# A change to a kernel

A Trainium2 kernel in raw Bass. Each change is traced through the code before it is run; then its result is given, and at the end why.

## The inputs

From the reference program:

~~~python
kernel_name = 'mk_lm_tower_d2_tok_ids512_r4_d7c9fa'
~~~

The reference program's inputs, by name, type and shape:

~~~text
x: int32 [8, 512]
L0_tok_W: float32 [128, 8000]
L0_tok_b: float32 [128]
L0_attn_ln_g: float32 [128]
L0_attn_ln_b: float32 [128]
L0_attn_wq: float32 [128, 128]
L0_attn_bq: float32 [128]
L0_attn_wk: float32 [128, 128]
L0_attn_bk: float32 [128]
L0_attn_wv: float32 [128, 128]
L0_attn_bv: float32 [128]
L0_attn_wo: float32 [128, 128]
L0_attn_bo: float32 [128]
L0_ffn_gate_w: float32 [8, 128]
L0_ffn_w1: float32 [8, 384, 128]
L0_ffn_w3: float32 [8, 384, 128]
L0_ffn_w2: float32 [8, 128, 384]
L0_ffn_sw1: float32 [768, 128]
L0_ffn_sw3: float32 [768, 128]
L0_ffn_sw2: float32 [128, 768]
L1_attn_mu_r: float32 [128]
L1_attn_mu_k: float32 [128]
L1_attn_mu_v: float32 [128]
L1_attn_mu_w: float32 [128]
L1_attn_Wr: float32 [128, 128]
L1_attn_Wk: float32 [128, 128]
L1_attn_Wv: float32 [128, 128]
L1_attn_Wg: float32 [128, 128]
L1_attn_Ww: float32 [128, 128]
L1_attn_decay_A: float32 [128]
L1_attn_decay_B: float32 [128]
L1_attn_decay_base: float32 [128]
L1_attn_u: float32 [8, 16]
L1_attn_gn_w: float32 [128]
L1_attn_gn_b: float32 [128]
L1_attn_Wout: float32 [128, 128]
L1_ffn_Wr: float32 [128, 8]
L1_ffn_W1: float32 [8, 128, 512]
L1_ffn_b1: float32 [8, 512]
L1_ffn_W2: float32 [8, 512, 128]
L1_ffn_b2: float32 [8, 128]
~~~

## The kernel

This version passes the check below. Parts that the changes do not touch are left out, as marked.

~~~python
import concourse.bass as bass
from concourse import mybir
from contextlib import ExitStack
class Chain:
    def __init__(self, eng, sem):
        self.eng, self.sem, self.base, self.n = eng, sem, 0, 0
    def step(self, ins):
        ins.then_inc(self.sem, 1)
        self.n += 1
    def wait(self, apart=None):
        self.eng.wait_ge(self.sem, self.base + self.n)
        if apart is not None:
            self.eng.nop().then_inc(apart, 1)
    def link(self, ins, apart=None):
        self.step(ins)
        self.wait(apart)
# ... lines 17 to 22 left out
def wait(eng, sem, value):
    if not (isinstance(value, int) and value <= 0):
        eng.wait_ge(sem, value)
def turns(eng, n, body, last=False):
# ... lines 27 to 31 left out
def lm_tower(nc, t, out, upto=3):
# ... lines 33 to 35 left out
    P = 128
# ... lines 37 to 44 left out
    FT = t["f1"].shape[2] // P
# ... lines 46 to 55 left out
    NG = NH // GH
    ctx = ExitStack()
    with ctx:
# ... lines 59 to 67 left out
        bank = ctx.enter_context(nc.psum_tensor("bank", [P, 8, 512], fp32))
        h = sb("h", [P, NT, D])
        ident = sb("ident", [P, P])
# ... lines 71 to 81 left out
        yT = sb("yT", [P, T])
# ... lines 83 to 91 left out
        vec = sb("vec", [P, 8])
# ... lines 93 to 156 left out
        same_e, before = sb("same_e", [P, P]), sb("before", [P, P])
# ... lines 158 to 221 left out
        s_s1, s_max, s_m = sem("s_s1"), sem("s_max"), sem("s_m")
        s_mrow, s_qm = sem("s_mrow"), sem("s_qm")
# ... lines 224 to 270 left out
        CONSTS = [(vec[:, :], t["vec"]), (ident[:, :], t["ident"]), (wq[:, :], t["wq"]), (wk[:, :], t["wk"]),
# ... lines 272 to 289 left out
        NQ = GH * TQ
        NU1, NU2 = NG * NQ, NG * TQ * 2
        EARLY = 4
        block = ctx.enter_context(nc.Block())
        @block.sync
        def _(sp):
# ... lines 296 to 310 left out
            def load_rows(i, par):
                g = 2 * i + par
                wait(sp, s_tr, TQ * (g - 1))
# ... lines 314 to 345 left out
            def load(i):
                for par in range(2):
                    wait(sp, s_fo, 4 * i + 2 * par - 2)
# ... lines 349 to 358 left out
        def _(pool):
# ... lines 360 to 418 left out
            def turn(b, bg, par):
                for e in range(DK):
                    if e == 1 and not (isinstance(b, int) and b == B - 1):
                        token_rstd(b + 1)
                    pool.wait_ge(s_vbc, DK * b + e + 1)
                    wait(pool, s_scan, DK * b + e - 1)
                    pool.tensor_tensor(kv[:, e % 2, :], k1[:, par, :], v_all[:, e % 2, :], ALU.mult).then_inc(s_kv, 1)
                    if e:
                        add_directions(b, e - 1)
                    elif bg is not None:
                        add_directions(bg, DK - 1)
                    if e == 7 and bg is not None:
                        group_rstd(bg)
            def add_directions(b, e):
                pool.wait_ge(s_scan, DK * b + e + 1)
                wait(pool, s_term, DK * b + e - 1)
# ... lines 435 to 454 left out
            def gather(i, m):
                n = 4 * i + m
                pool.wait_ge(s_lists, 1)
                wait(pool, s_xt, n - 1)
                if not (isinstance(n, int) and n < 4):
                    pool.nop().then_inc(s_apart_pool, 1)
                    pool.wait_ge(s_scatter[m % 2], 16 * TQ * (2 * i + m // 2 - 1))
                pool.nop().then_inc(s_apart_pool, 1)
                pool.tensor_copy(now_id[:, m, :], list_id[:, ds(n * TQ, TQ)]).then_inc(s_now, 1)
                pool.wait_ge(s_now, n + 1)
                pool.nop().then_inc(s_apart_pool, 1)
                for q in range(TQ):
                    pool.indirect_dma_start(
                        out=picked[:, m % 2, q, :], out_offset=None, in_=y_rows,
                        in_offset=bass.IndirectOffsetOnAxis(ap=now_id[:, m, q:q + 1], axis=0),
                        bounds_check=B * T - 1, oob_is_err=False).then_inc(s_gather[m % 2], 16)
            def scatter(i, m):
                n = 4 * i + m
                if m % 2 == 0:
                    for half in range(2):
                        wait(pool, s_scatter[half], 16 * TQ * (2 * i + m // 2))
                        pool.nop().then_inc(s_apart_pool, 1)
                pool.wait_ge(s_wy, n + 1)
                pool.nop().then_inc(s_apart_pool, 1)
                for q in range(TQ):
                    pool.indirect_dma_start(
                        out=out_flat, out_offset=bass.IndirectOffsetOnAxis(ap=now_id[:, m % 4, q:q + 1], axis=0),
                        in_=out_rows[:, m % 2, q, :], in_offset=None, bounds_check=B * T - 1,
                        compute_op=ALU.add).then_inc(s_scatter[m % 2], 16)
            for par in range(2):
                pool.wait_ge(s_ystore[par], 16 * B // 2)
            pool.wait_ge(s_out, 16)
            def experts(i):
                for m in range(4):
                    gather(i, m)
                    if not (isinstance(i, int) and m < 2):
                        scatter(i, m - 2)
            turns(pool, NE // 2, experts)
            scatter(NE // 2, -2)
            scatter(NE // 2, -1)
            phase_end(pool, 5)
        @block.scalar
        def _(act_e):
            act_e.wait_ge(*consts_in)
            def turn(by, bx, par):
                for u in range(NU2):
                    if by is not None:
                        exponentials(by, u)
# ... lines 503 to 512 stand in the diff
                            rows_of_heads(bx, 1 - par, u - 2)
                if by is not None:
                    contexts_out(by, 1)
            def exponentials(b, u):
                a = u // 2
                act_e.wait_ge(s_s2, NU2 * b + u + 1)
                if a >= 2:
                    act_e.wait_ge(s_av, 8 * b + a - 1)
                s = 4 + 2 * (u % 2)
                nc.scalar.activation(probs[:, u % 4, :, :], bank[:, s:s + 2, :], ACT.Exp,
                                     scale=SCALE).then_inc(s_exp, 1)
            def contexts_out(b, g):
                act_e.wait_ge(s_av, 8 * b + 4 * g + 4)
                nc.scalar.activation(ctx_raw[:, g, :], bank[:, 1, :], ACT.Copy).then_inc(s_ctx, 1)
            def rows_of_heads(b, par, p):
                wait(act_e, s_qm, 4 * b)
                act_e.wait_ge(s_rep, 8 * b + 2 * p + 1)
                nc.scalar.activation(q_rows[:, p, :], bank[:, 2, :], ACT.Copy).then_inc(s_repc, 1)
                act_e.wait_ge(s_rep, 8 * b + 2 * p + 2)
                nc.scalar.activation(k_rows[:, par, p, :], bank[:, 3, :], ACT.Identity,
                                     bias=vec[:, 4:5]).then_inc(s_repc, 1)
            turn(None, 0, 1)
            with act_e.Fori(0, B // 2 - 1) as i:
                turn(2 * i, 2 * i + 1, 0)
                turn(2 * i + 1, 2 * i + 2, 1)
            turn(B - 2, B - 1, 0)
            turn(B - 1, None, 1)
            phase_end(act_e, 0)
            if upto < 1:
                return
            act_e.wait_ge(s_weights0, 16 * len(WEIGHTS0))
            for b in range(B):
                act_e.wait_ge(s_byt, b + 1)
                nc.scalar.activation(yT_all[:, b * T:(b + 1) * T], bank[:, 2 + b % 2, :], ACT.Copy).then_inc(s_bytc, 1)
            act_e.wait_ge(s_logc, 1)
            nc.scalar.activation(score[:, :, :], score[:, :, :], ACT.Exp).then_inc(s_escore, 1)
            def shared(b0, b1):
                with act_e.Fori(b0, b1) as b:
                    for n in range(SHT):
                        act_e.wait_ge(s_gu, SHT * b + n + 1)
                        if n >= 2:
                            act_e.wait_ge(s_actv, SHT * b + n - 1)
                        nc.scalar.activation(gated[:, n % 2, :], bank[:, 2 + 2 * (n % 2), :],
                                             ACT.Silu).then_inc(s_silu, 1)
            def tiles(i):
                for m in range(8):
                    n = 8 * i + m
                    act_e.wait_ge(s_eup, n + 1)
                    wait(act_e, s_eact, n - 1)
# ... lines 562 to 584 left out
            def turn(b, bx, par):
                for e in range(DK):
                    if b is not None:
                        act_e.wait_ge(s_vb, DK * b + e + 1)
                        wait(act_e, s_kv, DK * b + e - 1)
                        nc.scalar.activation(v_all[:, e % 2, :], bank[:, 1 + e % 2, :], ACT.Copy).then_inc(s_vbc, 1)
                    if bx is not None and e in READY:
                        READY[e](bx, 1 - par)
            def neighbours(b, par):
                act_e.wait_ge(s_cyt, b + 1)
                nc.scalar.activation(yT[:, :], bank[:, 6, :], ACT.Copy).then_inc(s_cytc, 1)
                act_e.wait_ge(s_cytc, b + 1)
                for s, shift in enumerate((0, 1, -1, 2)):
                    r = slice(32 * s, 32 * s + 32)
                    for o, i, n in ((max(shift, 0), max(-shift, 0), T - abs(shift)),
                                    (0 if shift > 0 else T + shift, T - shift if shift > 0 else 0, abs(shift))):
                        if n:
                            last = nc.scalar.activation(x_star[r, o:o + n], yT[r, i:i + n], ACT.Copy)
# ... lines 603 to 609 left out
            def decay_of(b, par):
                act_e.wait_ge(s_w, 3 * b + 1)
                nc.scalar.activation(decay[:, par, :], decay[:, par, :], ACT.Exp, scale=vec1[:, 5:6],
                                     bias=vec1[:, 6:7]).then_inc(s_w, 1)
# ... lines 614 to 647 left out
            nc.scalar.activation(prob[:, :], prob[:, :], ACT.Exp, bias=neg_top[:, :],
                                 accum_out=part_sum[:, :]).then_inc(s_pexp, 1)
            phase_end(act_e, 4)
            def experts(i):
                for m in range(4):
                    n, x = 4 * i + m, m // 2
                    act_e.wait_ge(s_xt, n + 1)
                    nc.scalar.activation(pickedT[:, m % 2, :], bank[:, m % 2, :], ACT.Copy).then_inc(s_xtc, 1)
                    for k in range(FT):
                        act_e.wait_ge(s_up, FT * n + k + 1)
                        act_e.nop().then_inc(s_apart_act, 1)
                        nc.scalar.activation(act[:, FT * (m % 2) + k, :], bank[:, 2 + k, :], ACT.Gelu,
                                             bias=fb1[:, ds(i * 2 * FT + x * FT + k, 1)]).then_inc(s_gelu, 1)
            turns(act_e, NE // 2, experts)
            phase_end(act_e, 5)
        @block.vector
        def _(dve):
            ch = Chain(dve, s_dve)
            v = nc.vector
            dve.wait_ge(*consts_in)
            v.tensor_copy(ident_r[:, :], ident[:, :]).then_inc(s_setup, 1)
            v.tensor_copy(spread[:, :, :], spread_f[:, :, :]).then_inc(s_setup, 1)
            v.memset(ones_row[:, :], 1.0).then_inc(s_setup, 1)
            v.memset(max_cols[:, :, :, :].bitcast(fp32), 0.0).then_inc(s_setup, 1)
            ch.link(v.memset(v_tok[:, :, :, :], 0.0))
            v.memset(v_tok[:, :, :, :].rearrange("p a q (h c) -> p (a q h) c", c=32)[:, :, DK:DK + 1],
                     1.0).then_inc(s_setup, 1)
            def embedded(b):
                tiles_b = range(TQ * b, TQ * (b + 1))
                hb = h[:, TQ * b:TQ * (b + 1), :]
                dve.wait_ge(s_emb[b], 16 * TQ)
                ch.link(v.tensor_tensor(hb, hb, tok_b[:, None, :].broadcast_to([P, TQ, D]), ALU.add))
                for j in tiles_b:
                    last = v.bn_stats(stats[:, j, :], h[:, j, :])
                ch.link(last)
                for j in tiles_b:
                    last = v.bn_aggr(mv[:, j, :], stats[:, j, :])
                ch.link(last)
                c = slice(TQ * b, TQ * (b + 1))
                v.tensor_scalar(var_eps[:, c], mv[:, c, 1], EPS, None, ALU.add).then_inc(s_var, 1)
            def inner_variance(b):
                c = slice(TQ * b, TQ * (b + 1))
                dve.wait_ge(s_rstd, b + 1)
                ch.link(v.tensor_tensor(var_eps[:, c], rstd[:, c], rstd[:, c], ALU.mult))
                ch.link(v.tensor_tensor(var_eps[:, c], var_eps[:, c], mv[:, c, 1], ALU.mult))
                v.tensor_scalar(var_eps[:, c], var_eps[:, c], EPS, None, ALU.add).then_inc(s_var2, 1)
            def both_norms(b):
# ... lines 695 to 701 stand in the diff
                def finish(f):
                    if by is not None:
                        f(by)
                ready(heads_in, 1 - par)
                ready(maxes, range(0, 16))
                ready(max_parts, 0)
                ready(maxes, range(16, 18))
                ready(add_max_rows, 1 - par, 0)
                ready(maxes, range(18, 20))
                ready(add_max_rows, 1 - par, 1)
                ready(maxes, range(20, 24))
                finish(reciprocals)
                ready(maxes, range(24, 28))
# ... lines 715 to 729 stand in the diff
                                       ALU.add, ALU.subtract).then_inc(s_split, 1)
                dve.wait_ge(s_qkv, 3 * b + 2)
                ch.link(v.scalar_tensor_tensor(k_full[:, :], bank[:, 3, :], vec[:, 3:4], pe[:, :],
                                               ALU.add, ALU.add))
                ch.link(v.tensor_copy(part[:, 2, :], k_full[:, :]))
                v.tensor_tensor(part[:, 3, :], k_full[:, :], part[:, 2, :].bitcast(fp32),
                                ALU.subtract).then_inc(s_split, 1)
                dve.wait_ge(s_qkv, 3 * b + 3)
                v.tensor_tensor(v_tok[:, par, :, :].rearrange("p q (h c) -> p q h c", c=32)[:, :, :, 0:DK],
                                bank[:, 0, :].rearrange("p (q h d) -> p q h d", q=TQ, h=NH),
                                bv[:, :].rearrange("p (h d) -> p h d", h=NH)[:, None, :, :]
                                .broadcast_to([P, TQ, NH, DK]), ALU.add).then_inc(s_v, 1)
            def maxes(b, units):
                for m in units:
                    h4, qt = (m % NQ) // TQ, m % TQ
                    dve.wait_ge(s_s1, NU1 * b + m + 1)
                    v.tensor_reduce(neg_max[:, m // NQ, qt, h4:h4 + 1], bank[:, 2 + m % 2, :], AX, ALU.max,
                                    negate=True).then_inc(s_max, 1)
            def max_parts(b, g):
                dve.wait_ge(s_max, NU1 * b + NQ * (g + 1))
                hi = [max_cols[:, 2 * g + pp, :, :].rearrange("p q (a c) -> p q a c", a=2)[:, :, :, 3 * DK]
                      for pp in range(2)]
                lo = [max_cols[:, 2 * g + pp, :, :].rearrange("p q (a c) -> p q a c", a=2)[:, :, :, 3 * DK + 1]
                      for pp in range(2)]
                for pp in range(2):
                    last = v.tensor_copy(hi[pp], neg_max[:, g, :, 2 * pp:2 * pp + 2])
                ch.link(last)
                for pp in range(2):
                    last = v.tensor_tensor(lo[pp], neg_max[:, g, :, 2 * pp:2 * pp + 2], hi[pp].bitcast(fp32),
                                           ALU.subtract)
                last.then_inc(s_m, 1)
            def add_max_rows(b, par, p):
                dve.wait_ge(s_mrow, 4 * b + p + 1)
                v.tensor_tensor(qm_rows[:, par, p, :], q_rows[:, p, :].bitcast(fp32), bank[:, 0, :],
                                ALU.add).then_inc(s_qm, 1)
            def reciprocals(b):
                dve.wait_ge(s_sum, b + 1)
                ch.link(v.reciprocal(recip[:, :], bank[:, 1, 0:NG * TQ * GH]))
                v.tensor_copy(recip_cols[:, :, :, :].rearrange("p g q (a c) -> p (g q a) c", a=GH),
                              recip[:, :, None].broadcast_to([P, NG * TQ * GH, 32])).then_inc(s_rec, 1)
            def divide(b):
                for g in range(NG):
                    dve.wait_ge(s_bc, 2 * b + g + 1)
                    v.tensor_tensor(ctx_n[:, g, :], ctx_raw[:, g, :], bank[:, 1 - g, :], ALU.mult).then_inc(s_cn, 1)
            def add_output(b):
                dve.wait_ge(s_o, b + 1)
                hb = h[:, ds(b * TQ, TQ), :]
                ch.link(v.tensor_tensor(hb, hb, bank[:, 1, :].rearrange("p (q d) -> p q d", q=TQ), ALU.add))
# ... lines 778 to 791 stand in the diff
            phase_end(dve, 0)
            if upto < 1:
                return
            dve.wait_ge(s_weights0, 16 * len(WEIGHTS0))
            dve.wait_ge(s_routing, 16 * len(ROUTING))
            def row(a, j):
                return a[:, ds(j, 1), :].rearrange("p a d -> p (a d)")
            def statistics(b, signal):
                for j in range(b * TQ, (b + 1) * TQ):
                    last = v.bn_stats(stats[:, j, :], h[:, j, :])
                ch.link(last)
                for j in range(b * TQ, (b + 1) * TQ):
                    last = v.bn_aggr(mv[:, j, :], stats[:, j, :])
                ch.link(last)
                c = slice(b * TQ, (b + 1) * TQ)
                v.tensor_scalar(var_eps[:, c], mv[:, c, 1], EPS, None, ALU.add).then_inc(signal, 1)
            def normalise_b(b):
                dve.wait_ge(s_brstd, b + 1)
                for j in range(b * TQ, (b + 1) * TQ):
                    last = v.tensor_scalar(y_all[:, j, :], h[:, j, :], mv[:, j, 0:1], rstd[:, j:j + 1],
                                           ALU.subtract, ALU.mult)
                last.then_inc(s_by, 1)
            for b in range(B):
                statistics(b, s_bvar)
                if b:
                    normalise_b(b - 1)
            normalise_b(B - 1)
            wide = [P, NT, NE]
            dve.wait_ge(s_logit, 1)
            ch.link(v.tensor_copy(logit[:, :, :], bank[:, 1, 0:NT * NE].rearrange("p (j e) -> p j e", e=NE)))
            ch.link(v.tensor_reduce(top[:, :], logit[:, :, :], AX, ALU.max))
            v.tensor_tensor(score[:, :, :], logit[:, :, :], top[:, :, None].broadcast_to(wide),
                            ALU.subtract).then_inc(s_logc, 1)
            dve.wait_ge(s_escore, 1)
            ch.link(v.tensor_reduce(top[:, :], score[:, :, :], AX, ALU.add))
            ch.link(v.reciprocal(top[:, :], top[:, :]))
            ch.link(v.tensor_tensor(score[:, :, :], score[:, :, :], top[:, :, None].broadcast_to(wide), ALU.mult))
            pairs = [P, NT, NE, NE]
            other, own = score[:, :, None, :].broadcast_to(pairs), score[:, :, :, None].broadcast_to(pairs)
            v.tensor_tensor(better[:, :, :, :], other, own, ALU.is_gt)
            ch.link(v.tensor_tensor(tied[:, :, :, :], other, own, ALU.is_equal))
            ch.link(v.tensor_tensor(tied[:, :, :, :], tied[:, :, :, :], tri[:, None, :, :].broadcast_to(pairs),
                                    ALU.mult))
            ch.link(v.tensor_tensor(better[:, :, :, :].rearrange("p q e f -> p (q e f)"),
                                    better[:, :, :, :].rearrange("p q e f -> p (q e f)"),
                                    tied[:, :, :, :].rearrange("p q e f -> p (q e f)"), ALU.add))
            ch.link(v.tensor_reduce(rank_e[:, :, :], better[:, :, :, :], AX, ALU.add))
# ... lines 839 to 880 left out
            def shared(b):
# ... lines 882 to 889 left out
                ch.wait()
# ... lines 891 to 902 left out
            def rows_out(i, k):
                par = k % 2
                dve.wait_ge(s_edown, TQ * (2 * i + k + 1))
                wait(dve, s_estore[par], 16 * i)
# ... lines 907 to 943 left out
            def turn(b, bx, bg, par):
                for e in range(DK):
                    if b is not None:
                        scans(b, par, e)
                        if e:
                            terms(b, e - 1)
                        elif bg is not None:
                            terms(bg, DK - 1)
                    if bg is not None and e in FINISH:
                        FINISH[e](bg, 1 - par)
                    if bx is not None and e in READY:
                        READY[e](bx, 1 - par)
            def scans(b, par, e):
# ... lines 957 to 959 left out
                wait(dve, s_both, DK * b + e - 1)
# ... lines 961 to 964 left out
            def terms(b, e):
                dve.wait_ge(s_both, DK * b + e + 1)
                dve.wait_ge(s_kb, DK * b + e + 1)
                wait(dve, s_acc, DK * b + e - 1)
# ... lines 969 to 1015 left out
            def mix(*inputs):
                def part_of(b, par):
                    dve.wait_ge(s_star, b + 1)
                    for m in inputs:
                        v.scalar_tensor_tensor(mixed[:, m, :], x_star[:, :], keep_mu[:, m:m + 1], yT[:, :],
# ... lines 1021 to 1095 left out
            ch.wait()
# ... lines 1097 to 1119 left out
            ch.step(v.tensor_copy(slot_hi[:, :], slot_i[:, :]))
            ch.link(v.tensor_copy(w_a[:, :], comb1[:, :]))
            ch.link(v.tensor_tensor(w_rest[:, :], comb1[:, :], w_a[:, :], ALU.subtract))
            ch.link(v.tensor_copy(w_b[:, :], w_rest[:, :]))
            ch.link(v.tensor_tensor(w_c[:, :], w_rest[:, :], w_b[:, :], ALU.subtract))
            wide = [P, 2 * P, SH]
            ch.link(v.tensor_tensor(in_hi[:, :, :], slot_hi[:, :, None].broadcast_to(wide),
                                    count_up[:, None, 0:SH].broadcast_to(wide), ALU.is_equal))
            v.tensor_scalar(entry[:, :, 0, :], in_hi[:, :, :], row_no[:, :], None, ALU.mult)
            for n, a in enumerate((tile_no, w_a, w_b, w_c)):
                last = v.tensor_tensor(entry[:, :, 1 + n, :], in_hi[:, :, :], a[:, :, None].broadcast_to(wide),
                                       ALU.mult)
            last.then_inc(s_entry, 1)
            by_chunk = slot_lo[:, :].rearrange("p (k c) -> p k c", c=NC)
            def one_hots(c, par):
                wait(dve, s_hotc, 2 * NE * (c - 1))
                v.tensor_tensor(onehot[:, par, :, :], by_chunk[:, :, ds(c, 1)].broadcast_to([P, 2 * NE, P]),
                                count_up[:, None, :].broadcast_to([P, 2 * NE, P]),
                                ALU.is_equal).then_inc(s_hot, 1)
            def two_chunks(i):
                for par in range(2):
                    one_hots(2 * i + par, par)
            turns(dve, NC // 2, two_chunks)
            dve.wait_ge(s_hotc, 2 * NE * NC)
            ch.link(v.tensor_copy(list_raw[:, :, :, :].rearrange("p e a s -> p (e a s)"),
                                  bank[:, 2, 0:NE * 5 * SH]))
            ch.link(v.scalar_tensor_tensor(list_f[:, :, :], list_raw[:, :, 1, :], float(P), list_raw[:, :, 0, :],
                                           ALU.mult, ALU.add))
            ch.step(v.tensor_copy(list_id[:, :].rearrange("p (e s) -> p e s", e=NE), list_f[:, :, :]))
            ch.link(v.tensor_tensor(list_w[:, :, :], list_raw[:, :, 2, :], list_raw[:, :, 3, :], ALU.add))
            ch.link(v.tensor_tensor(list_w[:, :, :], list_w[:, :, :], list_raw[:, :, 4, :], ALU.add))
            dve.nop().then_inc(s_lists, 1)
            phase_end(dve, 4)
            lw = list_w[:, :, :].rearrange("p e s -> p (e s)")
            def experts(i):
                for m in range(4):
                    n = 4 * i + m
                    dve.wait_ge(s_fo, n + 1)
                    wait(dve, s_scatter[m % 2], 16 * TQ * (2 * i + m // 2))
                    for q in range(TQ):
                        last = v.tensor_scalar(out_rows[:, m % 2, q, :], bank[:, 6 + m % 2, q * P:(q + 1) * P],
                                               lw[:, ds(n * TQ + q, 1)], None, ALU.mult)
                    last.then_inc(s_wy, 1)
            turns(dve, NE // 2, experts)
            phase_end(dve, 5)
        @block.tensor
        def _(te):
# ... lines 1167 to 1173 stand in the diff
                            scores2(by, par, u)
# ... lines 1175 to 1187 stand in the diff
                if by is not None:
                    contexts(by, par, 7)
                if bx is not None:
                    max_rows(bx, None, 1)
                    scores1(bx, 1 - par, range(20, 24))
                if by is not None:
                    sums(by)
                if bx is not None:
                    scores2(bx, 1 - par, 0)
                    scores1(bx, 1 - par, range(24, 28))
                if by is not None:
                    broadcast_recips(by, bx)
                if bx is not None:
                    scores2(bx, 1 - par, 1)
# ... lines 1202 to 1207 stand in the diff
                    scores2(bx, 1 - par, 3)
# ... lines 1209 to 1223 stand in the diff
                last.then_inc(s_qkv, 1)
            def rows_of_heads(b, p):
                for to_k in range(2):
                    n = 2 * p + to_k
                    te.wait_ge(s_split, 2 * b + 1 + to_k)
                    if n >= 2:
                        te.wait_ge(s_repc, 8 * b + n - 1)
                    for lo in range(2):
                        last = mm(bank[:, 2 + to_k, :], spread[:, 2 * to_k + lo, p * P:(p + 1) * P],
                                  part[:, 2 * to_k + lo, :], start=(lo == 0), stop=(lo == 1))
                    last.then_inc(s_rep, 1)
            def scores1(b, par, units):
                for m in units:
                    g, h4, qt = m // NQ, (m % NQ) // TQ, m % TQ
                    if m == 0:
                        te.wait_ge(s_repc, 8 * b + 8)
                    if m >= 2:
                        te.wait_ge(s_max, NU1 * b + m - 1)
                    p, r = 2 * g + h4 // 2, 64 * (h4 % 2)
                    mm(bank[:, 2 + m % 2, :], q_rows[r:r + 64, p, qt * P:(qt + 1) * P],
                       k_rows[r:r + 64, par, p, :], start=True, stop=True).then_inc(s_s1, 1)
            def max_rows(b, by, p):
                te.wait_ge(s_m, 2 * b + p // 2 + 1)
                if p == 0:
                    te.wait_ge(s_v, b + 1)
                elif p == 2 and by is not None:
                    te.wait_ge(s_cn, 2 * by + 2)
                else:
                    te.wait_ge(s_qm, 4 * b + p)
                for q in range(TQ):
                    last = mm(bank[:, 0, q * P:(q + 1) * P], max_cols[:, p, q, :], ident_r[:, :],
                              start=True, stop=True)
                last.then_inc(s_mrow, 1)
            def scores2(b, par, u):
                g, kt, pp = u // 8, (u % 8) // 2, u % 2
                p = 2 * g + pp
                te.wait_ge(s_qm, 4 * b + p + 1)
                if u >= 2:
                    te.wait_ge(s_exp, NU2 * b + u - 1)
                for hh in range(2):
                    r = 64 * hh
                    last = mm(bank[:, 4 + 2 * (u % 2) + hh, :], k_rows[r:r + 64, par, p, kt * P:(kt + 1) * P],
                              qm_rows[r:r + 64, par, p, :], start=True, stop=True)
                last.then_inc(s_s2, 1)
            def contexts(b, par, a):
                g, kt = a // 4, a % 4
                te.wait_ge(s_exp, NU2 * b + 2 * a + 2)
                if a == 0:
                    te.wait_ge(s_qm, 4 * b + 4)
                elif a == 4:
                    te.wait_ge(s_ctx, 2 * b + g)
                for h4 in range(GH):
                    last = mm(bank[32 * h4:32 * h4 + 32, 1, :],
                              v_tok[:, par, kt, g * P + 32 * h4:g * P + 32 * h4 + 32],
                              probs[:, (2 * a) % 4 + h4 // 2, h4 % 2, :],
                              start=(kt == 0), stop=(kt == TQ - 1), tile_position=(0, 32 * h4))
                last.then_inc(s_av, 1)
            def sums(b):
                te.wait_ge(s_ctx, 2 * b + 2)
                for g in range(NG):
                    for q in range(TQ):
                        last = mm(bank[:, 1, (g * TQ + q) * GH:(g * TQ + q + 1) * GH],
                                  ctx_raw[:, g, q * P:(q + 1) * P], pick_sum[:, :], start=True, stop=True)
                last.then_inc(s_sum, 1)
            def broadcast_recips(b, bx):
                te.wait_ge(s_rec, b + 1)
                if bx is not None:
                    te.wait_ge(s_qm, 4 * bx + 2)
                for g in range(NG):
                    for q in range(TQ):
                        last = mm(bank[:, 1 - g, q * P:(q + 1) * P], recip_cols[:, g, q, :], ident[:, :],
                                  start=True, stop=True)
                    last.then_inc(s_bc, 1)
            def output(b):
                te.wait_ge(s_cn, 2 * b + 2)
                for q in range(TQ):
                    o = bank[:, 1, q * P:(q + 1) * P]
# ... lines 1301 to 1310 stand in the diff
            if upto < 1:
                return
            te.wait_ge(s_weights0, 16 * len(WEIGHTS0))
            te.wait_ge(s_routing, 16 * len(ROUTING))
            for b in range(B):
                te.wait_ge(s_by, b + 1)
                if b >= 2:
                    te.wait_ge(s_bytc, b - 1)
                for q in range(TQ):
                    last = te.transpose(bank[:, 2 + b % 2, q * P:(q + 1) * P], y_all[:, b * TQ + q, :], ident[:, :])
                last.then_inc(s_byt, 1)
            te.wait_ge(s_bytc, B)
            for j in range(NT):
                last = mm(bank[:, 1, j * NE:(j + 1) * NE], yT_all[:, j * P:(j + 1) * P], gate_w[:, :],
                          start=True, stop=True)
            last.then_inc(s_logit, 1)
            te.wait_ge(s_before, 1)
            te.wait_ge(s_setup, 7)
            taken_all = chosen_e[:, :, :].rearrange("p e j -> p (e j)")
            mm(bank[:, 7, 0:NE * NT], strict[:, :], taken_all, start=True, stop=True)
            mm(bank[:, 0, 0:NE * NT], all_ones[:, :], taken_all, start=True, stop=True).then_inc(s_total, 1)
            def shared(b):
                for k in range(SHT):
                    c = slice(k * P, (k + 1) * P)
                    if k >= 2:
                        te.wait_ge(s_actv, SHT * b + k - 1)
                    g = 2 + 2 * (k % 2)
                    yT_b = yT_all[:, ds(b * T, T)]
                    mm(bank[:, g, :], sw1[:, c], yT_b, start=True, stop=True)
                    mm(bank[:, g + 1, :], sw3[:, c], yT_b, start=True, stop=True).then_inc(s_gu, 1)
                te.wait_ge(s_actv, SHT * b + SHT)
                for q in range(TQ):
                    for k in range(SHT):
                        last = mm(bank[:, 6, q * P:(q + 1) * P], act[:, k, q * P:(q + 1) * P],
                                  sw2[:, k, :], start=(k == 0), stop=(k == SHT - 1))
                last.then_inc(s_ye, 1)
            def expert_of(n):
                return te.value_load(owner[0:1, ds(n, 1)], min_val=0, max_val=NE - 1)
            def up(n, m):
                te.wait_ge(s_trc, n + 1)
                te.nop().then_inc(s_apart_te, 1)
                e = expert_of(n)
                for a, w in enumerate((w1, w3)):
                    last = mm(bank[:, 2 + 2 * (m % 2) + a, 0:HID], turned[:, (m - 2) % 4, HT, :],
                              w[:, ds(e, 1), :].rearrange("p a n -> p (a n)"), start=True, stop=True)
                last.then_inc(s_eup, 1)
            def turn(n, m, hidden=True, rows=True):
                if hidden:
                    te.wait_ge(s_eact, n)
                    for k in range(HT):
                        last = te.transpose(bank[:, 6 + m % 2, k * P:(k + 1) * P],
                                            act[:, SHT + (m - 1) % 2, k * P:(k + 1) * P], ident[:, :])
                if rows:
                    x = (m + 2) % 8
                    if x % TQ == 0:
                        te.wait_ge(s_xload[x // TQ], 16 * (load_turn(n, m) + 1))
                    last = te.transpose(bank[:, 6 + m % 2, HT * P:(HT + 1) * P], x_rows[:, x // TQ, x % TQ, :],
                                        ident[:, :])
                last.then_inc(s_tr, 1)
            def down(n, m):
                te.wait_ge(s_trc, n + 4)
                if m % TQ == 0:
                    wait(te, s_erows, group_of(n, m) - 1)
# ... lines 1374 to 1411 left out
            def turn(b, bx, bg, par):
                for e in range(DK):
                    if b is not None:
                        for ahead in ((0, 1) if e == 0 else (e + 1,)):
                            if ahead < DK:
                                broadcast_v(b, par, ahead)
                        broadcast_k(b, par, e)
                        if e >= 2:
                            add_term(b, bg, e - 2)
                        elif bg is not None:
                            add_term(bg, None, DK + e - 2)
                    if bg is not None and e in FINISH:
                        FINISH[e](bg)
                    if bx is not None and e in READY:
                        READY[e](bx, 1 - par)
            def broadcast_v(b, par, e):
                wait(te, s_vbc, DK * b + e - 1)
# ... lines 1429 to 1432 left out
            def broadcast_k(b, par, e):
                wait(te, s_term, DK * b + e - 1)
# ... lines 1435 to 1438 left out
            def add_term(b, bg, e):
                te.wait_ge(s_term, DK * b + e + 1)
                if e == 0 and bg is not None:
                    te.wait_ge(s_wkv, bg + 1)
                mm(bank[:, 7, :], ident[:, :], term[:, e % 2, :], start=(e == 0),
# ... lines 1444 to 1456 left out
            def turn_tokens(b, par):
                wait(te, s_sig, 2 * b)
                te.wait_ge(s_cy, b + 1)
                for q in range(TQ):
                    last = te.transpose(bank[:, 6, q * P:(q + 1) * P], y[:, q, :], ident[:, :])
                last.then_inc(s_cyt, 1)
            def project(bk, m):
                te_out = bank[:, bk, :]
                return mm(te_out, mix_w[:, m, :], mixed[:, m, :] if m < 4 else yT[:, :],
# ... lines 1466 to 1490 left out
            READY = {3: turn_tokens, 7: project_wk, 10: project_r, 11: project_v, 12: project_g, 14: sum_v}
# ... lines 1492 to 1510 left out
            for b in range(B):
# ... lines 1512 to 1514 left out
                for q in range(TQ):
                    last = te.transpose(bank[:, b % 2, q * P:(q + 1) * P], picked[:, b % 2, q, :], ident[:, :])
# ... lines 1517 to 1522 left out
            te.transpose(bank[0:1, 4, 0:P], part_top[:, :], ident[:, :]).then_inc(s_ptopt, 1)
# ... lines 1524 to 1538 left out
            for n in range(2):
                te.transpose(bank[:, 1, n * P:(n + 1) * P], slot[:, n * P:(n + 1) * P], ident[:, :])
                last = te.transpose(bank[:, 1, (2 + n) * P:(3 + n) * P], prob[:, n * P:(n + 1) * P], ident[:, :])
# ... lines 1542 to 1560 left out
            def experts(i):
                for m in range(4):
                    n, x = 4 * i + m, m // 2
                    te.wait_ge(s_gather[m % 2], 16 * TQ * (2 * i + x + 1))
                    for q in range(TQ):
                        last = te.transpose(bank[:, m % 2, q * P:(q + 1) * P], picked[:, m % 2, q, :], ident[:, :])
# ... lines 1567 to 1574 left out
            def down_block(i, m):
# ... lines 1576 to 1578 left out
                wait(te, s_wy, n - 1)
# ... lines 1580 to 1588 left out
def host_layout(x):
# ... lines 1590 to 1618 left out
    vec = c(np.stack([x["L0_attn_ln_g"], x["L0_attn_ln_b"], x["L0_attn_bq"], x["L0_attn_bk"],
# ... lines 1620 to 1626 left out
    return {
# ... lines 1628 to 1630 left out
        "vec": vec,
        "ident": np.eye(128, dtype=f),
# ... lines 1633 to 1676 left out
~~~

## The check

Each version is built for the chip and then run in the instruction-level simulator with its race detector on. The run must end, and the outputs must be finite and agree with the reference within bounds. A version can fail by a data race, a semaphore race, a deadlock, NaN or inf, wrong values, a read of memory that it has not written, or a refusal by the build. The simulator fills memory that was never written with NaN and refuses most reads of bytes that still belong to an earlier tile.

## Change 1, to the kernel above

~~~diff
--- before.py
+++ after.py
@@ -503,10 +503,11 @@
                         if u == 9:
                             contexts_out(by, 0)
                     if bx is not None:
-                        if u == EARLY - 1:
+                        if u == 1:
                             act_e.wait_ge(s_yt, bx + 1)
-                            nc.scalar.activation(yT[:, :], bank[:, 0, :], ACT.Identity, bias=vec[:, 1:2],
+                            nc.scalar.activation(yT[:, :], bank[:, 2, :], ACT.Identity, bias=vec[:, 1:2],
                                                  scale=vec[:, 0:1]).then_inc(s_ytc, 1)
+                        elif u == EARLY - 1:
                             rows_of_heads(bx, 1 - par, 0)
                             rows_of_heads(bx, 1 - par, 1)
                         elif EARLY <= u < EARLY + 2:
@@ -695,7 +696,7 @@
                 c = slice(TQ * b, TQ * (b + 1))
                 dve.wait_ge(s_rstd2, b + 1)
                 ch.link(v.tensor_tensor(rstd[:, c], rstd[:, c], rstd2[:, c], ALU.mult))
-            def turn(by, bx, par):
+            def turn(by, bx, par, bn=None):
                 def ready(f, *a):
                     if bx is not None:
                         f(bx, *a)
@@ -715,15 +716,18 @@
                 finish(divide)
                 ready(maxes, range(28, 32))
                 ready(max_parts, 1)
+                if bn is not None:
+                    normalise_a(bn)
                 ready(add_max_rows, 1 - par, 2)
                 finish(add_output)
                 ready(add_max_rows, 1 - par, 3)
-            def heads_in(b, par):
+            def normalise_a(b):
                 for j in range(TQ):
                     last = v.tensor_scalar(y[:, j, :], h[:, ds(b * TQ + j, 1), :].rearrange("p a d -> p (a d)"),
                                            mv[:, ds(b * TQ + j, 1), 0], rstd[:, ds(b * TQ + j, 1)],
                                            ALU.subtract, ALU.mult)
                 last.then_inc(s_y, 1)
+            def heads_in(b, par):
                 dve.wait_ge(s_qkv, 3 * b + 1)
                 ch.link(v.tensor_scalar(part[:, 0, :], bank[:, 2, :], vec[:, 2:3], None, ALU.add))
                 v.scalar_tensor_tensor(part[:, 1, :], bank[:, 2, :], vec[:, 2:3], part[:, 0, :].bitcast(fp32),
@@ -778,14 +782,16 @@
             embedded(0)
             inner_variance(0)
             both_norms(0)
+            normalise_a(0)
             turn(None, 0, 1)
             for stage in (embedded, inner_variance, both_norms):
                 for b in range(1, B):
                     stage(b)
+            normalise_a(1)
             with dve.Fori(0, B // 2 - 1) as i:
                 ch.enter(i, 2 * (5 + 2))
-                turn(2 * i, 2 * i + 1, 0)
-                turn(2 * i + 1, 2 * i + 2, 1)
+                turn(2 * i, 2 * i + 1, 0, 2 * i + 2)
+                turn(2 * i + 1, 2 * i + 2, 1, 2 * i + 3)
             ch.leave(B // 2 - 1)
             turn(B - 2, B - 1, 0)
             turn(B - 1, None, 1)
@@ -1167,7 +1173,7 @@
             te.wait_ge(*consts_in)
             te.wait_ge(s_setup, 5)
             mm = te.matmul
-            def turn(by, bx, par):
+            def turn(by, bx, par, bn=None):
                 for u in range(NU2):
                     if by is not None:
                         if u >= EARLY:
@@ -1175,13 +1181,11 @@
                         if u >= 3 and u % 2:
                             contexts(by, par, (u - 3) // 2)
                     if bx is not None:
-                        if u == 0:
-                            turn_tokens(bx)
-                        elif u == 1:
+                        if u == 1:
                             project(bx)
-                        elif u < 6:
+                        elif 2 <= u < 6:
                             rows_of_heads(bx, u - 2)
-                        else:
+                        elif u >= 6:
                             if u == 15:
                                 max_rows(bx, None, 0)
                             scores1(bx, 1 - par, range(2 * (u - 6), 2 * (u - 5)))
@@ -1202,6 +1206,8 @@
                     scores1(bx, 1 - par, range(28, 32))
                     scores2(bx, 1 - par, 2)
                     max_rows(bx, by, 2)
+                if bn is not None:
+                    turn_tokens(bn)
                 if by is not None:
                     output(by)
                 if bx is not None:
@@ -1209,15 +1215,15 @@
                     max_rows(bx, by, 3)
             def turn_tokens(b):
                 te.wait_ge(s_y, b + 1)
-                wait(te, s_qm, 4 * b)
+                wait(te, s_max, NU1 * b)
                 for q in range(TQ):
-                    last = te.transpose(bank[:, 0, q * P:(q + 1) * P], y[:, q, :], ident[:, :])
+                    last = te.transpose(bank[:, 2, q * P:(q + 1) * P], y[:, q, :], ident[:, :])
                 last.then_inc(s_yt, 1)
             def project(b):
                 te.wait_ge(s_ytc, b + 1)
-                wait(te, s_max, NU1 * b)
                 mm(bank[:, 2, :], wq[:, :], yT[:, :], start=True, stop=True).then_inc(s_qkv, 1)
                 mm(bank[:, 3, :], wk[:, :], yT[:, :], start=True, stop=True).then_inc(s_qkv, 1)
+                wait(te, s_qm, 4 * b)
                 for q in range(TQ):
                     last = mm(bank[:, 0, q * P:(q + 1) * P], yT[:, q * P:(q + 1) * P], wv[:, :],
                               start=True, stop=True)
@@ -1301,10 +1307,12 @@
                     for g in range(NG):
                         last = mm(o, ctx_n[:, g, q * P:(q + 1) * P], wo[:, g, :], start=(g == 0), stop=(g == NG - 1))
                 last.then_inc(s_o, 1)
+            turn_tokens(0)
             turn(None, 0, 1)
+            turn_tokens(1)
             with te.Fori(0, B // 2 - 1) as i:
-                turn(2 * i, 2 * i + 1, 0)
-                turn(2 * i + 1, 2 * i + 2, 1)
+                turn(2 * i, 2 * i + 1, 0, 2 * i + 2)
+                turn(2 * i + 1, 2 * i + 2, 1, 2 * i + 3)
             turn(B - 2, B - 1, 0)
             turn(B - 1, None, 1)
             phase_end(te, 0)
~~~

### Trace

1. The hunks, in diff order.
 - ACT `turn`: the `yT` activation moves from u == 3 to u == 1 and reads bank 2 instead of bank 0 (`s_yt`, `s_ytc`). `rows_of_heads` 0 and 1 stay at u == 3.
 - DVE `turn`: gains `bn`.
 - DVE body: `normalise_a(bn)` runs after `max_parts` 1. It is split off the front of `heads_in` and touches `y`, `h`, `mv`, `rstd`, `s_y`.
 - DVE prologue and loop: `normalise_a(0)`, `normalise_a(1)`, and bn = 2i+2, 2i+3.
 - PE `turn`: gains `bn`. `turn_tokens` leaves u == 0, and `turn_tokens(bn)` comes after `max_rows(bx, by, 2)`.
 - `turn_tokens` writes bank 2 and waits on `s_max` instead of `s_qm`. `project` drops the `s_max` wait and takes `s_qm` before the V matmuls.
 - PE prologue and loop: `turn_tokens(0)`, `turn_tokens(1)`, same bn values.

2. Does every batch get exactly one normalise, one transpose and one `yT` copy, in order? On DVE: 0 before `turn(None, 0, 1)`, 1 before the loop. Loop trip i=0 gives 2 and 3, trip i gives 2i+2 and 2i+3, and the last trip i=B/2-2 gives B-2 and B-1. PE has the same list. ACT copies bx in each turn with a bx: 0, 1, 2, ..., B-1. `s_y` and `s_yt` reach b+1 for batch b, as the waits ask. Closed.

3. Does `normalise_a(bn)` overwrite `y` while the transposes of bn-1 read it? In that turn bx = bn-1, and DVE has passed `dve.wait_ge(s_qkv, 3 * b + 1)` in `heads_in(bx)`. That increment is on a PE matmul issued after `turn_tokens(bx)`. The Trainium skill's TensorE page says matmuls start and complete in program order, and a transpose is a matmul with transpose mode on, so the transposes are finished. `normalise_a(1)` likewise follows `heads_in(0)`. Closed.

4. Are the inputs of `normalise_a` complete? `normalise_a(0)` follows `both_norms(0)`, whose last line is a `ch.link` on `rstd`. `normalise_a(1)` and all loop calls follow the stage loop for b in 1..B-1, whose `both_norms` calls each end in a link, and `mv` was linked in `embedded`. `add_output(by)` writes the rows of `h` for by, while bn = by+2 is read. Statistics for the next phase come after the last turn. Closed.

5. Does the chain constant still hold? `ch.enter(i, 2 * (5 + 2))`. `heads_in` has links on `part[:, 0]`, `k_full` and `part[:, 2]`, three. `max_parts` has one for each g, two. `reciprocals` and `add_output` give two more. `normalise_a` has no link, and the removed front of `heads_in` had none. 5 + 2 stands.

6. Is bank 2 free when `turn_tokens(bn)` writes? It waits `s_max` >= NU1*bn = 32*(bx+1), with NU1 = NG*NQ = 32. Maxes of bx run 0..31 and DVE increments `s_max` each time, so all reads of banks 2 and 3 for bx are done. ACT's `q_rows` copies from bank 2 were waited for by `s_repc, 8 * b + 8` at m == 0. After the transposes, the rest of the turn uses bank 1 (`output`), bank 0 (`max_rows` 3) and banks 6 and 7 (`scores2` 3). `scores1` 28..31 was issued earlier. Bank 2 holds the transposes until the next turn.

7. `project(b)` writes bank 2 after `te.wait_ge(s_ytc, b + 1)`, so ACT's read is complete. Bank 3 has lost its own `s_max` wait. Is it covered? PE passed the same value NU1*b in `turn_tokens(b)`, earlier in its stream, so the bank 3 maxes had completed. For b=0 nothing precedes. Closed.

8. Bank 0: the V matmuls follow `wait(te, s_qm, 4 * b)`. This says `add_max_rows` 3 of b-1 has read bank 0. The g=1 reciprocal broadcast in bank 0 was read by `divide`, and `max_rows` p=2 waited `s_cn, 2 * by + 2` before reusing the bank. The Q and K matmuls ahead of the wait touch only banks 2 and 3. ACT no longer reads bank 0 in this chain. Closed.

9. `yT`: ACT overwrites it at u == 1 for bx. Could the V matmuls of bx-1 still read it? `s_yt` = bx+1 comes from transposes issued after `project(bx-1)` in PE order, in the loop and in the prologue (`turn_tokens(1)` after `turn(None, 0, 1)`). Closed.

10. `part`, `k_full` and `v_tok[par]` are rewritten by `heads_in(b)`. The waits on `s_qkv` 3b+1..3b+3 are still there, and `project(b)` is still issued after `rows_of_heads(b-1)` and `contexts(b-2)`. The ordering does not depend on the moved lines.

11. Deadlock at the end of a turn? PE order: `scores1` 28..31, `scores2(bx, 2)`, `max_rows` 2, `turn_tokens(bn)`, `output`, `scores2(bx, 3)`, `max_rows` 3. ACT in its next turn: exp 0, exp 1, then waits `s_yt` = bn+1.
 - `scores2(bx, 2)` needs `s_exp` 16*bx+1, exp 0, ahead of the ACT wait.
 - `scores2(bx, 3)` needs 16*bx+2, exp 1, also ahead. Exp 1 needs `scores2(bx, 1)`, already issued.
 - `turn_tokens(bn)` needs `s_y`, which DVE gives after `maxes` 28..31 and `max_parts` 1. These need only scores already issued, and `divide` needs `s_bc`, also issued.
 - `max_rows` 2 needs `s_m` from `max_parts` 1 and `s_cn` from `divide`; both precede `normalise_a` on DVE.
 DVE's `add_max_rows` 2 comes after `normalise_a` and waits on `max_rows` 2, issued before `turn_tokens`. No cycle.

12. Next turn start: PE `project` waits `s_ytc`. ACT exp 2 and 3 come after the copy and need `scores2` 2 and 3, issued in the previous turn. `s_qm` 4*bx needs `add_max_rows` 3, after `add_output`, which needs `output`, issued. `contexts` starts at u == 3 and needs exp 0 and 1. No cycle.

13. Prologue: `turn_tokens(0)` needs `s_y` 1, given by `normalise_a(0)` after batch 0 norms. Its `s_max` wait is with 0 and is skipped. PE has already waited for constants and `s_setup`, so `ident` is ready. `turn_tokens(1)` needs `s_max` 32 and `s_y` 2, after the DVE stage loop. ACT has done exp(0,0) and exp(0,1), so `scores2(0, 3)` has completed its wait. The engines making `rstd` are in left-out lines, but the stage order on DVE is the old one, and DVE needed the stages before batch 1 already.

14. Legality: the ACT read of PSUM bank 2 and the fp32 transposes of [128, 128] into 512 columns fit one bank. PE, ACT and DVE never meet on bank 2: PE's write, ACT's read (`s_yt`), PE's write (`s_ytc`) and DVE's read (`s_qkv`) are chained. No accumulation group is open in bank 2 at that point.

15. Semaphores: `s_y`, `s_yt` and `s_max` each have one incrementing engine in order in these lines, and all waits are monotone. The uses of `s_y` by other left-out code cannot be seen.

16. Weighing: nothing found. The riskiest new access is the transpose into bank 2 in the middle of the previous batch's turn, closed by `wait(te, s_max, NU1 * b)` together with the later `te.wait_ge(s_ytc, b + 1)`. What remains is unseen lines and the extra loop expressions. The forecast is that it passes.

Verdict before the run: it passes the check (chance of passing: 91 in 100).

### Result

The version passed the check.

## Why change 1 passed

A near version deadlocked:

~~~text
DeadlockException: Deadlock detected!
simulate(): machine quiescent with 30 timeline(s) still parked — deadlock:
  core 0 I-1651: parked on SemWait { wait: SyncWait { sync_type: semaphore, id: 130, ant_name: Some("s_yt"), wait_mode: sem_ge_reg, wait_value: None, wait_reg: Some("Activation_tmp_1648") }, receive_overhead_ns: 8 }
  core 0 I-3098: parked on SemWait { wait: SyncWait { sync_type: semaphore, id: 140, ant_name: Some("s_mrow"), wait_mode: sem_ge_imm, wait_value: Some(4), wait_reg: None }, receive_overhead_ns: 7 }
[cut]
~~~

From that version to this one:

~~~diff
--- before.py
+++ after.py
@@ -1309,5 +1309,6 @@
                 last.then_inc(s_o, 1)
             turn_tokens(0)
-            turn(None, 0, 1, 1)
+            turn(None, 0, 1)
+            turn_tokens(1)
             with te.Fori(0, B // 2 - 1) as i:
                 turn(2 * i, 2 * i + 1, 0, 2 * i + 2)
~~~

The tightest place is the start-up. PE must not wait for batch 1's normalised rows before it has issued everything that DVE needs to reach `normalise_a(1)`.

On DVE, `normalise_a(1)` stands after `turn(None, 0, 1)` and the stage loop. It alone lifts `s_y` to 2. On PE, `turn_tokens(1)` stands after `turn(None, 0, 1)`, so `max_rows` 3 of batch 0 is already issued when PE waits at `te.wait_ge(s_y, b + 1)`.

The near version called `turn(None, 0, 1, 1)`. This put `turn_tokens(1)` ahead of `max_rows` 3. PE then needs `s_y` 2, while DVE is still in `add_max_rows` 3 at `dve.wait_ge(s_mrow, 4 * b + p + 1)`, with value 4*0+3+1 = 4. The message shows a wait on `s_mrow` for 4, and ACT's wait on `s_yt`, a register value, likely 2 for bx = 1. PE's own wait on `s_y` is not in the printed part.

In the loop both engines place the work before row 3: DVE calls `normalise_a(bn)` before `ready(add_max_rows, 1 - par, 2)`, and PE calls `turn_tokens(bn)` after `max_rows(bx, by, 2)`. The deciding rule comes from the code: each engine's wait blocks its later instructions, so the increment awaited must not depend on them.

On a chip. No chip run of this version is shown, and a pass in the simulator leaves that open.

The trace in hindsight. The forecast was right. Step 11 decided the steady state: it ordered PE, ACT and DVE around `turn_tokens(bn)` and found no cycle. Step 13 covered the prologue with `s_max` 32 and `s_y` 2, but did not say that the place after `turn(None, 0, 1)` is what avoids the cycle through `s_mrow` 4. Recounts agree: 3+2+2 = 7 links, NU1 = 32, NU2 = 16. Steps 13 and 15 touched left-out lines, the makers of `rstd` and other uses of `s_y`; the pass settles those for the simulator only.

To carry over. When work for the next batch is moved into the current turn on several engines, check the prologue separately: the consumer's wait must not stand before an instruction that the producer needs to reach its increment.
